# A change to a kernel

A Trainium2 kernel in raw Bass. Each change is traced through the code before it is run; then its result is given, and at the end why.

## The inputs

From the reference program:

~~~python
kernel_name = 'mk_cond_resid_d2_seqx_r8_f7ff6c'
~~~

The reference program's inputs, by name, type and shape:

~~~text
x: float32 [128, 32, 512]
itok_B_78_3631: int32 [128]
itok_B_2_6: int32 [128]
L0_cond_log_dt: float32 [32]
L0_cond_C: float32 [32, 64, 2]
L0_cond_log_A_real: float32 [32, 64]
L0_cond_A_imag: float32 [32, 64]
L0_cond_D: float32 [32]
L1_cond_W_gate: float32 [1376, 512]
L1_cond_W_up: float32 [1376, 512]
L1_cond_W_down: float32 [512, 1376]
L1_cond_A_gate: float32 [1, 16, 16, 512]
L1_cond_B_gate: float32 [1, 16, 1376, 16]
L1_cond_A_up: float32 [1, 16, 16, 512]
L1_cond_B_up: float32 [1, 16, 1376, 16]
L1_cond_A_down: float32 [1, 16, 16, 1376]
L1_cond_B_down: float32 [1, 16, 512, 16]
~~~

## The kernel

This version passes the check below. Parts that the changes do not touch are left out, as marked.

~~~python
from contextlib import ExitStack
import concourse.bass as bass
from concourse import mybir
F32 = mybir.dt.float32
F16 = mybir.dt.float16
I32 = mybir.dt.int32
ALU = mybir.AluOpType
ACT = mybir.ActivationFunctionType
P = 128
NB, NH, NL = 128, 32, 512
NST = 64
FF = 1376
R = 16
NAD = 16
KL = NL // P
FT = (FF + P - 1) // P
FLAST = FF - (FT - 1) * P
FH0 = 6 * P
FH1 = FF - FH0
FHS = [FH0, FH1]
CA, CC = 16, 32
KROW = NL + P
NW = 2 * KL * FF + FT * NL
WD0 = 2 * KL * FF
WCH = WD0 // NH
TB = 8
NT = NB // TB
TOK = TB * NH
Q = TOK // P
assert WD0 % NH == 0 and WCH <= NL
S_X, S_W, S_T, S_ACT, S_T2 = 8.0, 256.0, 4.0, 4.0, 2.0
G_SCALE = S_X * S_W
O_SCALE = S_ACT * S_W
assert S_T * S_W == 0.5 * G_SCALE and S_T2 * S_W == 0.5 * O_SCALE
TWO_PI = 6.283185307179586
PI_HI = 6.28125
PI_LO = TWO_PI - PI_HI
INV_HI = 0.15915493667125702
INV_LO = 1 / TWO_PI - INV_HI
TURN = 6.283185
LN2 = 0.6931471805599453
LN2_HI = 0.693145751953125
LN2_LO = LN2 - LN2_HI
MAGIC = 12582912.0
EXP_C = [1 / 5040, 1 / 720, 1 / 120, 1 / 24, 1 / 6, 0.5, 1.0, 1.0]
NLA = 2 * KL * R * NAD // 4
NLB = FF // 2
OFF_B = 4 * NLA
OFF_AD = OFF_B + 8 * NLB
NLD = 4 * FT * R
OFF_BD = OFF_AD + 4 * NLD
def build(nc, xt, wall, lora, par, dvec, length, adapter, out):
    ctx = ExitStack()
    with ctx:
        def sb(name, shape, dt):
            return ctx.enter_context(nc.sbuf_tensor(name, shape, dt))
        def sem(name):
            return ctx.enter_context(nc.semaphore(name))
        krev = nc.dram_tensor("krev", [NH, KROW], F32, kind="Internal").ap()
        a_scr = nc.dram_tensor("a_scr", [NAD, P, 2, 2 * KL * R], F16, kind="Internal").ap()
        b_scr = nc.dram_tensor("b_scr", [NAD, 3, R, 2, FF], F16, kind="Internal").ap()
        ad_scr = nc.dram_tensor("ad_scr", [NAD, P, 2, FT * R], F16, kind="Internal").ap()
        bd_scr = nc.dram_tensor("bd_scr", [NAD, 2, R, 2, NL], F16, kind="Internal").ap()
        w_hi = sb("w_hi", [P, NW], F16)
        w_lo = sb("w_lo", [P, NW], F16)
        x1 = sb("x1", [P, KL, NH, NB], F32)
        up_lora = sb("up_lora", [P, 4 * 2 * FF], F16)
# ... lines 68 to 74 left out
        wring = sb("wring", [P, 4, NL], F32)
# ... lines 76 to 96 left out
        NE = CA + CC + 1
        NX = NH * NE
        def tmp(i, n0, shape):
            n = 1
            for s in shape:
                n *= s
            v = wf[i][:, n0:n0 + n]
            if len(shape) == 2:
                v = v.rearrange("p (a b) -> p a b", a=shape[0])
            return v
# ... lines 107 to 118 left out
        lags = wf[1][:, at1:at1 + NE]
        ioti = wf[1][:, at1 + 64:at1 + 64 + KL * NB]
        leni = wf[1][:, at1 + 64 + KL * NB:at1 + 64 + KL * NB + NB].bitcast(I32)
        lenf = wf[1][:, at1 + 64 + KL * NB + NB:at1 + 64 + KL * NB + 2 * NB]
        at1 += 64 + KL * NB + 2 * NB
        zrow = wf[1][0:NH, at1:at1 + P]
        onehot = wf[1][0:1, at1 + P:at1 + P + CA]
# ... lines 126 to 128 left out
        def col(n=NH):
            s0[0] += n
            assert small0 + s0[0] <= NW // 2
            return wf[1][:, small0 + s0[0] - n:small0 + s0[0]]
        params = col(5 * NH)
# ... lines 134 to 137 left out
        a_re, d_re, d_im, e_re, e_im, w_re, w_im, den, ct_re, ct_im, u1, u2, coef_p, coef_q = \
            [col() for _ in range(14)]
        ps = ctx.enter_context(nc.psum_tensor("ps", [P, 8, 512], F32))
        s_par = sem("s_par")
        s_x = sem("s_x")
        s_pool = sem("s_pool")
        s_v = sem("s_v")
        s_a = sem("s_a")
        s_k = sem("s_k")
        s_kd = sem("s_kd")
        assert FT % 2 == 1
        HB = 4
        HT = 8
        SPLIT, SPLIT_FIRST = ((1, 3), 5), ((4, 6), 7)
        AD_AT = 6
        SPLIT_AT = {2: (0, 1), 3: (2,), 4: (3, 4), 5: (5,), 6: (6,), 7: (7, 8), 8: (9,), 9: (10,)}
        BD_AT = (2, 6)
        assert NH // HT * 2 == 8
        s_s = [sem(f"s_s{i}") for i in range(HB)]
        s_r = sem("s_r")
        s_w = [sem(f"s_w{i}") for i in range(HB)]
        s_y = sem("s_y")
        s_ym = sem("s_ym")
        s_x1 = sem("s_x1")
        s_wh = sem("s_wh")
        s_wl = sem("s_wl")
        s_ai = [sem(f"s_ai{i}") for i in range(4)]
        s_ah0 = sem("s_ah0")
        s_al0 = sem("s_al0")
        s_as = sem("s_as")
        s_bi = [sem(f"s_bi{i}") for i in range(2)]
# ... lines 169 to 197 left out
        s_al = sem("s_al")
# ... lines 199 to 206 left out
        def wait(eng, s, v):
            if not isinstance(v, int) or v > 0:
                eng.wait_ge(s, v)
        block = ctx.enter_context(nc.Block())
        NPAR = 4
        def parts(flat, n):
            return flat[:, 0:2 * n].bitcast(F32), flat[:, 2 * n:3 * n], flat[:, 3 * n:4 * n]
        def piece_a(i):
            return parts(up_lora[:, 2 * FF * i:2 * FF * (i + 1)], NLA)
        def piece_b(blk):
            return parts(up_lora[:, 2 * FF * blk:2 * FF * (blk + 1)], NLB)
        def piece_ad():
            return parts(ad_buf[:].rearrange("p b e k r -> p (b e k r)"), NLD)
        def piece_bd():
            return parts(down_lora[:, :], NL)
        V_STEP = {}
        V_KSB = [0]
        G_STEP = {"exp": 22, "mag": 23, "fac2": 24}
        def vector_part_a(dve, v):
            n = [0]
            def step(ins, name=None):
                n[0] += 1
                ins.then_inc(s_v, 1)
                dve.wait_ge(s_v, n[0])
                if name:
                    V_STEP[name] = n[0]
            def exp_poly(x, k, r, p, o):
                step(v.tensor_scalar(k, x, 1 / LN2, -125.0, ALU.mult, ALU.max))
                step(v.tensor_scalar(k, k, 126.0, MAGIC, ALU.min, ALU.add))
                step(v.tensor_scalar(k, k, MAGIC, None, ALU.subtract))
                step(v.scalar_tensor_tensor(r, k, -LN2_HI, x, ALU.mult, ALU.add))
                step(v.scalar_tensor_tensor(r, k, -LN2_LO, r, ALU.mult, ALU.add))
                step(v.tensor_scalar(p, r, EXP_C[0], None, ALU.mult))
                for c in EXP_C[1:-1]:
                    step(v.scalar_tensor_tensor(p, p, c, r, ALU.add, ALU.mult))
                step(v.tensor_scalar(o.bitcast(I32), k, 127.0, 8388608.0, ALU.add, ALU.mult))
                step(v.scalar_tensor_tensor(o, p, 1.0, o, ALU.add, ALU.mult))
            def bc(x, m):
                return x.unsqueeze(2).to_broadcast([x.shape[0], NH, m])
# ... lines 246 to 281 left out
            step(v.tensor_tensor(u2, e_re, a_im, ALU.mult))
            step(v.tensor_tensor(u1, u1, u2, ALU.subtract))
            step(v.tensor_tensor(w_im, u1, den, ALU.mult))
            step(v.tensor_tensor(u1, c_re, w_re, ALU.mult))
            step(v.tensor_tensor(u2, c_im, w_im, ALU.mult))
            step(v.tensor_tensor(ct_re, u1, u2, ALU.subtract))
            step(v.tensor_tensor(u1, c_re, w_im, ALU.mult))
            step(v.tensor_tensor(u2, c_im, w_re, ALU.mult))
# ... lines 290 to 298 left out
            step(v.tensor_tensor(g1, g1, mag_t[:, :, FAC1], ALU.mult), "factors")
            step(v.tensor_copy(lenf, leni))
            step(v.tensor_tensor(mask, lenf.unsqueeze(1).to_broadcast([P, KL, NB]),
                                 ioti.rearrange("p (k b) -> p k b", k=KL), ALU.is_gt))
            step(v.memset(pair_sel[:], 0.0))
            for b in range(4):
                step(v.memset(pair_sel[32 * b:32 * b + 32, b % 2:b % 2 + 1], 1.0))
            dve.wait_ge(s_k, 1)
            step(v.tensor_copy(ksb[0:CA, 0:16].rearrange("p h c -> p (h c)"), ps[0:CA, 4, :]))
            V_KSB[0] = n[0]
        @block.vector
        def _(dve):
            v = nc.vector
            vector_part_a(dve, v)
            def head(h, j):
                dve.wait_ge(s_y, h + 1)
                v.tensor_tensor(ym[:, j % 2, :], ps[:, j % 2, :], mask.rearrange("p k b -> p (k b)"),
                                ALU.mult).then_inc(s_ym, 1)
                dve.wait_ge(s_wh, h + 1)
                v.scalar_tensor_tensor(w_lo[:, bass.ds(h * WCH, WCH)], wring[:, j % HB, 0:WCH], S_W,
                                       w_hi[:, bass.ds(h * WCH, WCH)], ALU.mult, ALU.subtract).then_inc(s_wl, 1)
                xs = x1[:, :, bass.ds(h, 1), :].rearrange("p k a b -> p k (a b)")
                dve.wait_ge(s_ym, h + 1)
                v.tensor_tensor(xs, xs, ym[:, j % 2, :].rearrange("p (k b) -> p k b", k=KL),
                                ALU.add).then_inc(s_x1, 1)
            def piece_b_lo(g, blk):
                raw, hi, lo = piece_b(blk)
                dve.wait_ge(s_bh, g * 2 + blk + 1)
                v.scalar_tensor_tensor(lo, raw, S_W, hi, ALU.mult, ALU.subtract).then_inc(s_bl, 1)
            def piece_ad_lo(g):
                raw, hi, lo = piece_ad()
                dve.wait_ge(s_adh, g + 1)
                v.scalar_tensor_tensor(lo, raw, S_W, hi, ALU.mult, ALU.subtract).then_inc(s_adl, 1)
            def heads(g, first):
                b_at, ad_at = SPLIT_FIRST if first else SPLIT
                for j in range(HT):
                    head(g * HT + j, j)
                    if j in b_at:
                        piece_b_lo(g, b_at.index(j))
                    if j == ad_at:
                        piece_ad_lo(g)
# ... lines 340 to 344 left out
            def stage_lo(t, par):
                dve.wait_ge(s_xh, t + 1)
                for k in range(KL):
                    v.scalar_tensor_tensor(xstage[:, par, 1, k].rearrange("p b h -> p h b"),
                                           x1[:, k, :, bass.ds(t * TB, TB)], S_X,
                                           xstage[:, par, 0, k].rearrange("p b h -> p h b"),
                                           ALU.mult, ALU.subtract).then_inc(s_xl, 1)
            def lora_pairs(t):
                dve.wait_ge(s_ta, t + 1)
# ... lines 354 to 363 left out
                v.scalar_tensor_tensor(val[:, :, 1, :], sel[:], 1.0, val[:, :, 0, :], ALU.mult,
                                       ALU.subtract).then_inc(s_val, 1)
                dve.wait_ge(s_val, t * 3 + 3)
                wait(dve, s_tp, t)
# ... lines 368 to 370 left out
            def lora_down(t):
                dve.wait_ge(s_d, (t + 1) * FT)
                wait(dve, s_t2p, t)
                for b in range(4):
                    rows = slice(32 * b, 32 * b + 32)
                    v.tensor_scalar(t2[rows, :, 2 * R * b:2 * R * b + R], ps[rows, 4:6, R * b:R * b + R],
                                    S_T2 / O_SCALE, None, ALU.mult).then_inc(s_t2h, 1)
                dve.wait_ge(s_t2h, (t + 1) * 4)
                for b in range(4):
                    rows = slice(32 * b, 32 * b + 32)
                    v.scalar_tensor_tensor(t2[rows, :, 2 * R * b + R:2 * R * (b + 1)],
                                           ps[rows, 4:6, R * b:R * b + R], S_T2 / O_SCALE,
                                           t2[rows, :, 2 * R * b:2 * R * b + R],
                                           ALU.mult, ALU.subtract).then_inc(s_t2, 1)
            def down_turned(t):
                dve.wait_ge(s_t2p, t + 1)
                wait(dve, s_acc, t)
                v.tensor_copy(t2a[:], ps[:, 6, 0:P].bitcast(F16).rearrange("p (q n) -> p q n", q=Q))\
                    .then_inc(s_t2a, 1)
            def evacuate(t):
                dve.wait_ge(s_acc, t + 1)
                wait(dve, s_out, t * 16)
                v.tensor_scalar(out_sb[:, 1, :], ps[:, 3, :], 1 / O_SCALE, None, ALU.mult).then_inc(s_ev1, 1)
            def block_act(t, par, m):
                n = t * FT + m
                turn = (par + m) % 2
                rows = slice(0, min(P, FF - m * P))
                dve.wait_ge(s_sg, n + 1)
                v.scalar_tensor_tensor(af[rows, turn], ps[rows, turn, TOK:2 * TOK], S_ACT / G_SCALE,
                                       sg[rows, turn], ALU.mult, ALU.mult).then_inc(s_af, 1)
                dve.wait_ge(s_ah, n + 1)
                v.tensor_tensor(act_hl[rows, m, 1], af[rows, turn], act_hl[rows, m, 0],
                                ALU.subtract).then_inc(s_al, 1)
            def piece_bd_lo(i):
                raw, hi, lo = piece_bd()
                dve.wait_ge(s_bdh, i + 1)
                v.scalar_tensor_tensor(lo, raw, S_W, hi, ALU.mult, ALU.subtract).then_inc(s_bdl, 1)
            def down_lo(m):
                dve.wait_ge(s_wh, NH + m + 1)
                v.scalar_tensor_tensor(w_lo[:, WD0 + m * NL:WD0 + (m + 1) * NL], wring[:, m % HB, :], S_W,
                                       w_hi[:, WD0 + m * NL:WD0 + (m + 1) * NL], ALU.mult,
                                       ALU.subtract).then_inc(s_wl, 1)
            def tile(t, par, first, last):
                for m in range(FT):
                    block_act(t, par, m)
                    if first and m in BD_AT:
                        piece_bd_lo(BD_AT.index(m))
                    for d in SPLIT_AT.get(m, ()) if first else ():
                        down_lo(d)
                    if m == 0 and not first:
                        lora_down(t - 1)
                    if m == 1 and not first:
                        down_turned(t - 1)
                    if m == 2 and not first:
                        evacuate(t - 1)
                    if m == 3 and not last:
                        stage_lo(t + 1, 1 - par)
                    if m == 6 and not last:
                        lora_pairs(t + 1)
            stage_lo(0, 0)
            lora_pairs(0)
            tile(0, 0, True, False)
            with dve.Fori(0, (NT - 2) // 2) as g:
                tile(g * 2 + 1, 1, False, False)
# ... lines 435 to 438 left out
            evacuate(NT - 1)
        @block.scalar
        def _(act):
            s = nc.scalar
            def piece_a_hi(i):
                raw, hi, _ = piece_a(i)
                act.wait_ge(s_ai[i], 16)
                s.activation(hi, raw, ACT.Copy, scale=S_W).then_inc(s_ah0, 1)
                act.wait_ge(s_ah0, 2 * i + 1)
                s.activation(raw, raw, ACT.Copy, scale=S_W).then_inc(s_ah0, 1)
            def piece_b_hi(g, blk, first):
                raw, hi, _ = piece_b(blk)
                act.wait_ge(s_bi[blk], 16 * (g + 1))
                if not first:
                    act.wait_ge(s_bs[blk], 16 * 3 * g)
                s.activation(hi, raw, ACT.Copy, scale=S_W).then_inc(s_bh, 1)
            def piece_ad_hi(g, first):
                raw, hi, _ = piece_ad()
                act.wait_ge(s_adi, 16 * (g + 1))
                if not first:
                    act.wait_ge(s_ads, 16 * 2 * g)
                s.activation(hi, raw, ACT.Copy, scale=S_W).then_inc(s_adh, 1)
            top, low = slice(0, NST), slice(NST, 2 * NST)
            act.wait_ge(s_pool, 14)
            act.wait_ge(s_v, V_STEP["theta"])
            s.activation(sin_t[:, :, 0:CA + 1], theta[:, :, 0:CA + 1], ACT.Sin, scale=-TURN).then_inc(s_a, 1)
            act.wait_ge(s_v, V_STEP["abs_1"])
            s.activation(cos_t[:, :, 0:CA + 1], abs_t[:, :, 0:CA + 1], ACT.Sin, bias=half_pi[:, 0:1],
                         scale=-TURN).then_inc(s_a, 1)
            s.activation(sin_t[low, :, FAC2], theta[low, :, FAC2], ACT.Sin, scale=-TURN).then_inc(s_a, 1)
            act.wait_ge(s_v, V_STEP["abs_2"])
            s.activation(sin_t[top, :, FAC2], abs_t[top, :, FAC2], ACT.Sin, bias=half_pi[top, 0:1],
                         scale=-TURN).then_inc(s_a, 1)
            act.wait_ge(s_g, G_STEP["mag"])
            s.activation(mag_t, mag_t, ACT.Exp).then_inc(s_a, 1)
            for i in range(4):
                piece_a_hi(i)
            def head(g, j, first):
                h = g * HT + j
                act.wait_ge(s_s[j % HB], 16 * (2 * g + j // HB + 1))
                if not first:
                    act.wait_ge(s_y, h - 1)
                s.activation(toep[:, j % 2, :], s_ring[:, j % HB, ::-1], ACT.Copy).then_inc(s_r, 1)
                act.wait_ge(s_w[j % HB], 16 * (2 * g + j // HB + 1))
                s.activation(w_hi[:, bass.ds(h * WCH, WCH)], wring[:, j % HB, 0:WCH], ACT.Copy, scale=S_W)\
                    .then_inc(s_wh, 1)
            def heads(g, first):
                b_at, ad_at = SPLIT_FIRST if first else SPLIT
                for j in range(HT):
                    head(g, j, first and j < 2)
                    if j in b_at:
                        piece_b_hi(g, b_at.index(j), first)
                    if j == ad_at:
                        piece_ad_hi(g, first)
            act.wait_ge(s_k, 1)
            s.activation(ksb[0:CA, 16:32].rearrange("p h c -> p (h c)"), ps[0:CA, 5, :], ACT.Copy).then_inc(s_a, 1)
            act.wait_ge(s_kd, 32)
            heads(0, True)
            with act.Fori(1, NH // HT) as g:
                heads(g, False)
            def stage_hi_first():
                for h0, h1 in ((0, NH - HT), (NH - HT, NH)):
                    act.wait_ge(s_x1, h1)
                    last = s.activation(xstage[:, 0, 0, :, :, h0:h1].rearrange("p k b h -> p k h b"),
                                        x1[:, :, h0:h1, 0:TB], ACT.Copy, scale=S_X)
                last.then_inc(s_xh, 1)
            def stage_hi(t, par):
                wait(act, s_acc, t - 1)
                s.activation(xstage[:, par, 0].rearrange("p k b h -> p k h b"),
                             x1[:, :, :, bass.ds(t * TB, TB)], ACT.Copy, scale=S_X).then_inc(s_xh, 1)
            def pairs_turned(t, par):
                act.wait_ge(s_tp, t + 1)
                wait(act, s_gu, (t - 1) * FT)
                s.activation(t_mov[0:3 * 2 * R, par].rearrange("p g q n -> p (g q n)"),
                             ps[0:3 * 2 * R, 6, 0:2 * P].bitcast(F16), ACT.Copy).then_inc(s_tm, 1)
            def evacuate(t):
                act.wait_ge(s_acc, t + 1)
                wait(act, s_out, t * 16)
                s.activation(out_sb[:, 0, :], ps[:, 2, :], ACT.Copy, scale=1 / O_SCALE).then_inc(s_ev0, 1)
            def block_act(t, par, m):
                n = t * FT + m
                turn = (par + m) % 2
                rows = slice(0, min(P, FF - m * P))
                act.wait_ge(s_gu, n + 1)
                wait(act, s_af, n - 1)
                s.activation(sg[rows, turn], ps[rows, turn, 0:TOK], ACT.Silu, scale=1 / G_SCALE).then_inc(s_sg, 1)
                act.wait_ge(s_af, n + 1)
                wait(act, s_d, n + 1 - FT)
                s.activation(act_hl[rows, m, 0], af[rows, turn], ACT.Copy).then_inc(s_ah, 1)
            def piece_bd_hi(i):
                raw, hi, _ = piece_bd()
                act.wait_ge(s_bdi, 16 * (i + 1))
                wait(act, s_bds, 16 * 4 * i)
                s.activation(hi, raw, ACT.Copy, scale=S_W).then_inc(s_bdh, 1)
            def down_hi(m):
                act.wait_ge(s_w[m % HB], 16 * (NH // HB + m // HB + 1))
                s.activation(w_hi[:, WD0 + m * NL:WD0 + (m + 1) * NL], wring[:, m % HB, :], ACT.Copy,
                             scale=S_W).then_inc(s_wh, 1)
            def tile(t, par, first, last):
                for m in range(FT):
                    block_act(t, par, m)
                    if first and m in BD_AT:
                        piece_bd_hi(BD_AT.index(m))
                    for d in SPLIT_AT.get(m, ()) if first else ():
                        down_hi(d)
                    if m == 2 and not first:
                        evacuate(t - 1)
                    if m == 3 and not last:
                        stage_hi(t + 1, 1 - par)
                    if m == 8 and not last:
                        pairs_turned(t + 1, 1 - par)
            stage_hi_first()
            pairs_turned(0, 0)
            tile(0, 0, True, False)
            with act.Fori(0, (NT - 2) // 2) as g:
                tile(g * 2 + 1, 1, False, False)
                tile(g * 2 + 2, 0, False, False)
            tile(NT - 1, 1, False, True)
            evacuate(NT - 1)
        @block.tensor
        def _(pe):
            mm = nc.tensor.matmul
            pe.wait_ge(s_v, V_STEP["factors"])
            pe.wait_ge(s_g, G_STEP["fac2"])
            for h in range(NH):
                c0 = CC * (h % 16)
                mm(ps[0:CA, 4 + h // 16, c0:c0 + CC], g1[:, h, :], fac2[:, h, :],
                   start=(h % 16 == 0), stop=False, skip_group_check=True)
            for i in range(2):
# ... lines 568 to 570 left out
            def head(h, j, first):
                pe.wait_ge(s_r, h + 1)
                if not first:
                    pe.wait_ge(s_ym, h - 1)
                for lk in range(KL):
                    for mk in range(lk + 1):
                        last = mm(ps[:, j % 2, lk * P:(lk + 1) * P], toep[:, j % 2, (lk - mk) * P:(lk - mk + 1) * P],
                                  x1[:, mk, bass.ds(h, 1), :].rearrange("p a b -> p (a b)"),
                                  start=(mk == 0), stop=(mk == lk))
                last.then_inc(s_y, 1)
            pe.wait_ge(s_x, 16 * (NH // HB))
            for j in range(HB):
                head(j, j, j < 2)
            with pe.Fori(1, NH // HB) as g:
                for j in range(HB):
                    head(g * HB + j, j, False)
            def lora_a(t, par):
                if not (isinstance(t, int) and t == 0):
                    pe.wait_ge(s_xl, (t + 1) * KL)
                pe.wait_ge(s_ga, 16 * TB * (t + 1))
                wait(pe, s_tt, t * 2)
                if isinstance(t, int) and t == 0:
                    pe.wait_ge(s_wl, NH)
                for q in range(Q):
                    for k in range(KL):
                        if isinstance(t, int) and t == 0:
                            pe.wait_ge(s_xl, k + 1)
                        for xe, ae in ((0, 0), (0, 1), (1, 0)):
                            last = mm(ps[:, 7, q * P:(q + 1) * P],
                                      xstage[:, par, xe, k, 4 * q:4 * q + 4, :].rearrange("p b h -> p (b h)"),
                                      a_buf[:, 4 * q:4 * q + 4, ae, k, :],
                                      start=(k == 0 and xe == 0 and ae == 0), stop=(k == KL - 1 and xe == 1))
                last.then_inc(s_ta, 1)
            def turn_pairs(t):
                pe.wait_ge(s_tt, (t + 1) * 2)
                wait(pe, s_t2a, t - 1)
                for g in range(2):
                    for q in range(Q):
                        last = nc.tensor.transpose(ps[0:3 * 2 * R, 6, (g * Q + q) * 64:(g * Q + q) * 64 + 64].bitcast(F16),
                                                   tt[:, q * 2 + g].rearrange("p j n -> p (j n)"), ident[:])
                last.then_inc(s_tp, 1)
            def gate_up(t, par, m, between=None):
                n = t * FT + m
                turn = (par + m) % 2
                f = min(P, FF - m * P)
                wait(pe, s_af, n - 1)
                half = 1 if m * P >= FH0 else 0
                fo = m * P - half * FH0
                for g in range(2):
                    o = ps[0:f, turn, g * TOK:(g + 1) * TOK]
                    for k in range(KL):
                        c0 = (g * KL + k) * FF + m * P
                        for we, xe in ((0, 0), (0, 1), (1, 0)):
                            w = (w_hi, w_lo)[we]
                            mm(o, w[:, c0:c0 + f], xstage[:, par, xe, k].rearrange("p b h -> p (b h)"),
                               start=(k == 0 and we == 0 and xe == 0), stop=False)
                    if m == 0 and g == 0:
                        if between is not None:
                            between()
                        pe.wait_ge(s_tm, t + 1)
                    if g == 0 and m * P in (0, FH0):
                        pe.wait_ge(s_gb[half], 16 * TB * (t + 1))
                    for j in range(4):
                        last = mm(ps[0:f, turn, g * TOK + 64 * j:g * TOK + 64 * j + 64],
                                  b_half[half][0:3 * 2 * R, j, g, fo:fo + f],
                                  t_mov[0:3 * 2 * R, par, g, j // 2, 64 * (j % 2):64 * (j % 2) + 64],
                                  start=False, stop=(j == 3))
                last.then_inc(s_gu, 1)
            def down(t, m):
                kf = min(P, FF - m * P)
                pe.wait_ge(s_al, t * FT + m + 1)
                if isinstance(t, int) and t == 0:
                    pe.wait_ge(s_wl, NH + m + 1)
                if m == 0:
                    pe.wait_ge(s_gad, 16 * TB * (t + 1))
                    wait(pe, s_ev0, t)
                    wait(pe, s_ev1, t)
                    wait(pe, s_t2, t * 4)
                for q in range(Q):
                    w = slice(WD0 + m * NL, WD0 + (m + 1) * NL)
                    for ae, we in ((0, 0), (0, 1), (1, 0)):
                        a = act_hl[0:kf, m, ae, q * P:(q + 1) * P]
                        first = m == 0 and ae == 0 and we == 0
                        mm(ps[:, 2 + q, :], a, (w_hi, w_lo)[we][0:kf, w], start=first, stop=False)
                        last = mm(ps[:, 4 + q, 0:4 * R], a, ad_buf[0:kf, 4 * q:4 * q + 4, we, m, :],
                                  start=first, stop=(m == FT - 1 and ae == 1))
                last.then_inc(s_d, 1)
            def turn_down(t):
                pe.wait_ge(s_t2, (t + 1) * 4)
                wait(pe, s_tm, t + 1)
                for q in range(Q):
                    last = nc.tensor.transpose(ps[:, 6, q * 64:q * 64 + 64].bitcast(F16), t2[:, q, :], ident[:])
                last.then_inc(s_t2p, 1)
            def finish(t, par):
                pe.wait_ge(s_t2a, t + 1)
                pe.wait_ge(s_gbd, 16 * TB * (t + 1))
                for q in range(Q):
                    for e in range(2):
                        mm(ps[:, 2 + q, :], t2a[:, q, :], bd_buf[:, q, e, :], start=False, stop=False)
                    for k in range(KL):
                        for e in range(2):
                            last = mm(ps[:, 2 + q, k * P:(k + 1) * P], xstage[:, par, e, k, 4 * q:4 * q + 4, :].rearrange("p b h -> p (b h)"),
                                      ident_x[:], start=False, stop=(k == KL - 1 and e == 1))
                last.then_inc(s_acc, 1)
            def tile(t, par, first, last):
                for m in range(FT):
                    gate_up(t, par, m, (lambda: turn_pairs(0)) if first and m == 0 else None)
                    if not first:
                        if m == 0:
                            down(t - 1, FT - 1)
                        if m == 1:
                            turn_down(t - 1)
                        if m == 2:
                            finish(t - 1, 1 - par)
                    if m == 6 and not last:
                        lora_a(t + 1, 1 - par)
                    if m == 8 and not last:
                        turn_pairs(t + 1)
                    for d in (DOWN_AT_0 if first else DOWN_AT).get(m, ()):
                        down(t, d)
            DOWN_AT_0 = {8: (0, 1, 2, 3, 4), 9: (5, 6, 7), 10: (8, 9)}
            DOWN_AT = {4: (0, 1, 2), 5: (3, 4), 6: (5,), 7: (6,), 8: (7,), 9: (8,), 10: (9,)}
            lora_a(0, 0)
            tile(0, 0, True, False)
            with pe.Fori(0, (NT - 2) // 2) as g:
                tile(g * 2 + 1, 1, False, False)
                tile(g * 2 + 2, 0, False, False)
            tile(NT - 1, 1, False, True)
            down(NT - 1, FT - 1)
            turn_down(NT - 1)
            finish(NT - 1, 1)
        @block.sync
        def _(sp):
            sp.dma_start(params, par).then_inc(s_par, 16)
            sp.dma_start(dval, dvec.unsqueeze(0)).then_inc(s_par, 16)
            sp.dma_start(leni, length.partition_broadcast(P)).then_inc(s_par, 16)
            sp.dma_start(adapter_sb[:], adapter).then_inc(s_par, 16)
            for i in range(4):
                sp.dma_start(piece_a(i)[0], lora[:, NLA * i:NLA * (i + 1)]).then_inc(s_ai[i], 16)
            for q in range(NH // HB):
                sp.dma_start(x1[:, :, q * HB:(q + 1) * HB, :],
                             xt[:, q].rearrange("p k (h b) -> p k h b", h=HB)).then_inc(s_x, 16)
            def indices(t):
                return [sp.value_load(adapter_sb[:, bass.ds(t * TB + j, 1)], min_val=0, max_val=NAD - 1)
                        for j in range(TB)]
            def fetch_a(t, idx):
                wait(sp, s_ta, t)
                for j, a in enumerate(idx):
                    sp.dma_start(a_buf[:, j].rearrange("p e k n -> p e (k n)"),
                                 a_scr[bass.ds(a, 1)].squeeze(0)).then_inc(s_ga, 16)
            def strip_load(h, slot, first):
                if not first:
                    sp.wait_ge(s_r, h - HB + 1)
                sp.dma_start(s_ring[:, slot, :], strip(h)).then_inc(s_s[slot], 16)
            def weight_load(h, slot, first):
                if not first:
                    sp.wait_ge(s_wl, h - HB + 1)
                sp.dma_start(wring[:, slot, 0:WCH], wall[:, bass.ds(h * WCH, WCH)]).then_inc(s_w[slot], 16)
            def strip(h):
                return bass.AP(krev.tensor, h * KROW, [[1, P], [1, NL]])
            def load_b(g, blk, first):
                src = lora[:, bass.ds(g * NLB + OFF_B + 4 * NLB * blk, NLB)]
                if not first:
                    sp.wait_ge(s_bl, g * 2 + blk - 1)
                sp.dma_start(piece_b(blk)[0], src).then_inc(s_bi[blk], 16)
            def store_b(g, blk):
                _, hi, lo = piece_b(blk)
                col = g * NLB
                sp.wait_ge(s_bl, g * 2 + blk + 1)
                for e, src in ((2, lo), (1, hi), (0, hi)):
                    dst = bass.AP(b_scr.tensor, col + (24 * blk + e) * R * 2 * FF,
                                  [[3 * R * 2 * FF, 8], [2 * FF, R], [1, NLB]])
                    sp.dma_start(dst, src).then_inc(s_bs[blk], 16)
            def load_ad(g, first):
                src = lora[:, bass.ds(g * NLD + OFF_AD, NLD)]
                if not first:
                    sp.wait_ge(s_adl, g)
                sp.dma_start(piece_ad()[0], src).then_inc(s_adi, 16)
            def store_ad(g):
                _, hi, lo = piece_ad()
                row = g * (4 * P * 2 * FT * R)
                sp.wait_ge(s_adl, g + 1)
                for e, src in ((1, lo), (0, hi)):
                    dst = bass.AP(ad_scr.tensor, row + e * FT * R, [[2 * FT * R, P], [P * 2 * FT * R, 4], [1, FT * R]])
                    sp.dma_start(dst, src.rearrange("p (a n) -> p a n", a=4)).then_inc(s_ads, 16)
            def store_a():
                for i in range(4):
                    sp.wait_ge(s_al0, i + 1)
                    for e, src in enumerate(piece_a(i)[1:]):
                        sp.dma_start(a_scr[4 * i:4 * i + 4, :, e, :].rearrange("a p n -> p a n"),
                                     src.rearrange("p (a n) -> p a n", a=4)).then_inc(s_as, 16)
# ... lines 762 to 780 left out
            sp.wait_ge(s_pool, 1)
            sp.dma_start(krev[:, NL:KROW], zrow).then_inc(s_kd, 16)
            sp.wait_ge(s_par, 16 * NPAR)
            adapters = indices(0)
            sp.wait_ge(s_v, V_KSB[0])
            sp.wait_ge(s_a, 6)
            sp.dma_start(krev[:, 0:NL].rearrange("h (a c) -> a h c", a=CA), ksb[0:CA]).then_inc(s_kd, 16)
            sp.wait_ge(s_kd, 32)
            heads(0, True)
# ... lines 790 to 796 left out
            def fetch_b(t, idx, half, prev):
                if prev:
                    sp.wait_ge(s_gu, (t - 1) * FT + (FH0 // P if half == 0 else FT))
                f0 = FH0 * half
                for j, a in enumerate(idx):
                    r0 = 3 * R * (j % 2)
                    sp.dma_start(b_half[half][r0:r0 + 3 * R, j // 2],
                                 b_scr[bass.ds(a, 1), :, :, :, f0:f0 + FHS[half]]
                                 .rearrange("a e r g f -> (a e r) g f")).then_inc(s_gb[half], 16)
            def fetch_ad(t, idx, prev):
                if prev:
                    sp.wait_ge(s_d, t * FT)
                else:
                    sp.wait_ge(s_ads, 16 * 2 * 4)
                for j, a in enumerate(idx):
                    sp.dma_start(ad_buf[:, j].rearrange("p e k n -> p e (k n)"),
                                 ad_scr[bass.ds(a, 1)].squeeze(0)).then_inc(s_gad, 16)
            def fetch_bd(t, idx, prev):
                if prev:
                    sp.wait_ge(s_acc, t)
                else:
                    sp.wait_ge(s_bds, 16 * 4 * 2)
                for j, a in enumerate(idx):
                    r0 = 2 * R * (j % 4)
                    sp.dma_start(bd_buf[r0:r0 + 2 * R, j // 4],
                                 bd_scr[bass.ds(a, 1)].rearrange("a e r g f -> (a e r) g f")).then_inc(s_gbd, 16)
            def load_down(m):
                sp.wait_ge(s_wl, NH + m + 1 - HB)
                sp.dma_start(wring[:, m % HB, :], wall[:, WD0 + m * NL:WD0 + (m + 1) * NL])\
                    .then_inc(s_w[m % HB], 16)
            def store(t):
                sp.wait_ge(s_ev0, t + 1)
                sp.wait_ge(s_ev1, t + 1)
                sp.dma_start(out[bass.ds(t * TOK, TOK), :].rearrange("(q p) n -> p q n", q=Q), out_sb[:])\
                    .then_inc(s_out, 16)
            fetch_b(0, adapters, 0, False)
            store_ad(NH // HT - 1)
            for m in range(HB):
                load_down(m)
            fetch_b(0, adapters, 1, False)
            second = indices(1)
            fetch_a(1, second)
            for m in range(HB, 7):
                load_down(m)
            fetch_ad(0, adapters, False)
            for m in range(7, FT):
                load_down(m)
            fetch_b(1, second, 0, True)
            fetch_bd(0, adapters, False)
            fetch_b(1, second, 1, True)
            fetch_ad(1, second, True)
            fetch_bd(1, second, True)
            with sp.Fori(2, NT) as t:
                idx = indices(t)
                store(t - 2)
                fetch_a(t, idx)
                fetch_b(t, idx, 0, True)
                fetch_b(t, idx, 1, True)
                fetch_ad(t, idx, True)
                fetch_bd(t, idx, True)
            store(NT - 2)
            store(NT - 1)
            sp.wait_ge(s_out, 16 * NT)
        @block.gpsimd
        def _(pool):
            g = nc.gpsimd
# ... lines 863 to 867 left out
            g.memset(lags[:, STEP:STEP + 1], 1.0).then_inc(s_pool, 1)
            g.iota(ioti.rearrange("p (k b) -> p k b", k=KL), [[P, KL], [0, NB]], base=0, channel_multiplier=1,
                   allow_small_or_imprecise_dtypes=True).then_inc(s_pool, 1)
            g.memset(onehot, 0.0).then_inc(s_pool, 1)
# ... lines 872 to 882 left out
            def step(ins):
                steps[0] += 1
                ins.then_inc(s_g, 1)
                pool.wait_ge(s_g, steps[0])
# ... lines 887 to 898 left out
            step(g.tensor_tensor(eg_o, eg_p, eg_o, ALU.mult))
            assert steps[0] == G_STEP["exp"], steps
            step(g.tensor_tensor(mag_t, d_re.unsqueeze(2).to_broadcast([P, NH, NE]),
                                 lags.unsqueeze(1).to_broadcast([P, NH, NE]), ALU.mult))
            pool.wait_ge(s_a, 5)
            step(g.tensor_tensor(fac2, mag_t[:, :, FAC2], sin_t[:, :, FAC2], ALU.mult))
            for i in range(4):
                raw, hi, lo = piece_a(i)
                pool.wait_ge(s_ah0, 2 * (i + 1))
                g.tensor_tensor(lo, raw, hi, ALU.subtract).then_inc(s_al0, 1)
            pool.wait_ge(s_y, NH)
            for i in range(2):
                wait(pool, s_bds, 16 * 4 * i)
                pool.dma_start(piece_bd()[0], lora[:, OFF_BD + i * NL:OFF_BD + (i + 1) * NL]).then_inc(s_bdi, 16)
                pool.wait_ge(s_bdl, i + 1)
                _, hi, lo = piece_bd()
                for d in range(2):
                    for e, src in enumerate((hi, lo)):
                        pool.dma_start(bd_scr[8 * i:8 * i + 8, d, :, e, :], src).then_inc(s_bds, 16)
def kernel(x, itok_B_78_3631, itok_B_2_6, L0_cond_log_dt, L0_cond_C, L0_cond_log_A_real, L0_cond_A_imag, L0_cond_D,
           L1_cond_W_gate, L1_cond_W_up, L1_cond_W_down, L1_cond_A_gate, L1_cond_B_gate, L1_cond_A_up,
           L1_cond_B_up, L1_cond_A_down, L1_cond_B_down):
    import numpy as np
    import concourse.bacc as bacc
    from concourse.bass_utils import run_bass_kernel_spmd
    def arr(a):
        return np.asarray(a)
    xt = arr(x).transpose(2, 1, 0).reshape(KL, P, NH // 4, 4 * NB).transpose(1, 2, 0, 3)
    wall = np.zeros((P, NW), np.float32)
    for g, w in enumerate((L1_cond_W_gate, L1_cond_W_up)):
        wall[:, g * KL * FF:(g + 1) * KL * FF] = arr(w).T.reshape(KL, P, FF).transpose(1, 0, 2).reshape(P, KL * FF)
    wd = np.zeros((FT * P, NL), np.float32)
    wd[:FF] = arr(L1_cond_W_down).T
    wall[:, WD0:] = wd.reshape(FT, P, NL).transpose(1, 0, 2).reshape(P, FT * NL)
    a_gu = np.stack([arr(L1_cond_A_gate)[0], arr(L1_cond_A_up)[0]])
    a_gu = a_gu.reshape(2, NAD, R, KL, P).transpose(4, 1, 3, 0, 2).reshape(P, 4, NLA)
    parts = [a_gu[:, i] for i in range(4)]
    b_t = [arr(b)[0].transpose(0, 2, 1).reshape(NAD * R, FF) for b in (L1_cond_B_gate, L1_cond_B_up)]
    parts += [b_t[gu][blk * P:(blk + 1) * P] for blk in range(2) for gu in range(2)]
    ad = np.zeros((NAD, R, FT * P), np.float32)
    ad[:, :, :FF] = arr(L1_cond_A_down)[0]
    ad = ad.reshape(NAD, R, FT, P).transpose(3, 0, 2, 1).reshape(P, 4, 4 * FT * R)
    bd = arr(L1_cond_B_down)[0].transpose(0, 2, 1).reshape(2, P, NL)
    parts += [ad[:, i] for i in range(4)] + [bd[0], bd[1]]
    c = arr(L0_cond_C)
    par = [np.broadcast_to(arr(L0_cond_log_dt), (NST, NH)), arr(L0_cond_log_A_real).T, arr(L0_cond_A_imag).T,
           c[:, :, 0].T, c[:, :, 1].T]
    par = np.tile(np.concatenate(par, axis=1), (2, 1))
    ins = {
        "xt": xt, "wall": wall, "lora": np.concatenate(parts, axis=1),
        "par": par, "dvec": arr(L0_cond_D),
        "length": arr(itok_B_78_3631), "adapter": arr(itok_B_2_6).reshape(1, NB),
    }
    nc = bacc.Bacc("TRN2", target_bir_lowering=False, num_devices=1)
    arrays, aps = {}, {}
    for name, a in ins.items():
        a = np.ascontiguousarray(a)
        arrays[name] = a
        aps[name] = nc.dram_tensor(name, a.shape, mybir.dt.from_np(a.dtype), kind="ExternalInput").ap()
    y = nc.dram_tensor("y", (NB * NH, NL), F32, kind="ExternalOutput").ap()
    build(nc, out=y, **aps)
    r = run_bass_kernel_spmd(nc, [arrays], core_ids=[0])
    return r.results[0]["y"].reshape(NB, NH, NL)
~~~

## The check

Each version is built for the chip and then run in the instruction-level simulator with its race detector on. The run must end, and the outputs must be finite and agree with the reference within bounds. A version can fail by a data race, a semaphore race, a deadlock, NaN or inf, wrong values, a read of memory that it has not written, or a refusal by the build. The simulator fills memory that was never written with NaN and refuses most reads of bytes that still belong to an earlier tile.

## Change 1, to the kernel above

~~~diff
--- before.py
+++ after.py
@@ -22,12 +22,17 @@
 KROW = NL + P
 NW = 2 * KL * FF + FT * NL
 WD0 = 2 * KL * FF
-WCH = WD0 // NH
+WM = 2 * KL * P
+EARLY = 8
+WCH = EARLY * WM // NH
+LATE = [(c, min(NL, WD0 - c)) for c in range(EARLY * WM, WD0, NL)]
+N_GU = len(LATE)
+LATE += [(WD0 + m * NL, NL) for m in range(FT)]
 TB = 8
 NT = NB // TB
 TOK = TB * NH
 Q = TOK // P
-assert WD0 % NH == 0 and WCH <= NL
+assert EARLY * WM % NH == 0 and WCH <= NL
 S_X, S_W, S_T, S_ACT, S_T2 = 8.0, 256.0, 4.0, 4.0, 2.0
 G_SCALE = S_X * S_W
 O_SCALE = S_ACT * S_W
@@ -150,7 +155,9 @@
         HT = 8
         SPLIT, SPLIT_FIRST = ((1, 3), 5), ((4, 6), 7)
         AD_AT = 6
-        SPLIT_AT = {2: (0, 1), 3: (2,), 4: (3, 4), 5: (5,), 6: (6,), 7: (7, 8), 8: (9,), 9: (10,)}
+        SPLIT_AT = {1: (0,), 2: (1, 2), 3: (3,), 4: (4, 5), 5: (6, 7), 6: (8,), 7: (9, 10), 8: (11, 12), 9: (13, 14),
+                    10: (15, 16)}
+        assert sorted(i for c in SPLIT_AT.values() for i in c) == list(range(len(LATE)))
         BD_AT = (2, 6)
         assert NH // HT * 2 == 8
         s_s = [sem(f"s_s{i}") for i in range(HB)]
@@ -311,12 +318,12 @@
             v = nc.vector
             vector_part_a(dve, v)
             def head(h, j):
+                dve.wait_ge(s_wh, h + 1)
+                v.scalar_tensor_tensor(w_lo[:, bass.ds(h * WCH, WCH)], wring[:, j % HB, 0:WCH], S_W,
+                                       w_hi[:, bass.ds(h * WCH, WCH)], ALU.mult, ALU.subtract).then_inc(s_wl, 1)
                 dve.wait_ge(s_y, h + 1)
                 v.tensor_tensor(ym[:, j % 2, :], ps[:, j % 2, :], mask.rearrange("p k b -> p (k b)"),
                                 ALU.mult).then_inc(s_ym, 1)
-                dve.wait_ge(s_wh, h + 1)
-                v.scalar_tensor_tensor(w_lo[:, bass.ds(h * WCH, WCH)], wring[:, j % HB, 0:WCH], S_W,
-                                       w_hi[:, bass.ds(h * WCH, WCH)], ALU.mult, ALU.subtract).then_inc(s_wl, 1)
                 xs = x1[:, :, bass.ds(h, 1), :].rearrange("p k a b -> p k (a b)")
                 dve.wait_ge(s_ym, h + 1)
                 v.tensor_tensor(xs, xs, ym[:, j % 2, :].rearrange("p (k b) -> p k b", k=KL),
@@ -405,10 +412,10 @@
                 raw, hi, lo = piece_bd()
                 dve.wait_ge(s_bdh, i + 1)
                 v.scalar_tensor_tensor(lo, raw, S_W, hi, ALU.mult, ALU.subtract).then_inc(s_bdl, 1)
-            def down_lo(m):
-                dve.wait_ge(s_wh, NH + m + 1)
-                v.scalar_tensor_tensor(w_lo[:, WD0 + m * NL:WD0 + (m + 1) * NL], wring[:, m % HB, :], S_W,
-                                       w_hi[:, WD0 + m * NL:WD0 + (m + 1) * NL], ALU.mult,
+            def late_lo(i):
+                c0, n = LATE[i]
+                dve.wait_ge(s_wh, NH + i + 1)
+                v.scalar_tensor_tensor(w_lo[:, c0:c0 + n], wring[:, i % HB, 0:n], S_W, w_hi[:, c0:c0 + n], ALU.mult,
                                        ALU.subtract).then_inc(s_wl, 1)
             def tile(t, par, first, last):
                 for m in range(FT):
@@ -416,7 +423,7 @@
                     if first and m in BD_AT:
                         piece_bd_lo(BD_AT.index(m))
                     for d in SPLIT_AT.get(m, ()) if first else ():
-                        down_lo(d)
+                        late_lo(d)
                     if m == 0 and not first:
                         lora_down(t - 1)
                     if m == 1 and not first:
@@ -530,17 +537,17 @@
                 act.wait_ge(s_bdi, 16 * (i + 1))
                 wait(act, s_bds, 16 * 4 * i)
                 s.activation(hi, raw, ACT.Copy, scale=S_W).then_inc(s_bdh, 1)
-            def down_hi(m):
-                act.wait_ge(s_w[m % HB], 16 * (NH // HB + m // HB + 1))
-                s.activation(w_hi[:, WD0 + m * NL:WD0 + (m + 1) * NL], wring[:, m % HB, :], ACT.Copy,
-                             scale=S_W).then_inc(s_wh, 1)
+            def late_hi(i):
+                c0, n = LATE[i]
+                act.wait_ge(s_w[i % HB], 16 * (NH // HB + i // HB + 1))
+                s.activation(w_hi[:, c0:c0 + n], wring[:, i % HB, 0:n], ACT.Copy, scale=S_W).then_inc(s_wh, 1)
             def tile(t, par, first, last):
                 for m in range(FT):
                     block_act(t, par, m)
                     if first and m in BD_AT:
                         piece_bd_hi(BD_AT.index(m))
                     for d in SPLIT_AT.get(m, ()) if first else ():
-                        down_hi(d)
+                        late_hi(d)
                     if m == 2 and not first:
                         evacuate(t - 1)
                     if m == 3 and not last:
@@ -614,12 +621,14 @@
                 turn = (par + m) % 2
                 f = min(P, FF - m * P)
                 wait(pe, s_af, n - 1)
+                if isinstance(t, int) and t == 0 and m >= EARLY:
+                    pe.wait_ge(s_wl, NH + sum(c < (m + 1) * WM for c, _ in LATE[:N_GU]))
                 half = 1 if m * P >= FH0 else 0
                 fo = m * P - half * FH0
                 for g in range(2):
                     o = ps[0:f, turn, g * TOK:(g + 1) * TOK]
                     for k in range(KL):
-                        c0 = (g * KL + k) * FF + m * P
+                        c0 = m * WM + (g * KL + k) * f
                         for we, xe in ((0, 0), (0, 1), (1, 0)):
                             w = (w_hi, w_lo)[we]
                             mm(o, w[:, c0:c0 + f], xstage[:, par, xe, k].rearrange("p b h -> p (b h)"),
@@ -640,7 +649,7 @@
                 kf = min(P, FF - m * P)
                 pe.wait_ge(s_al, t * FT + m + 1)
                 if isinstance(t, int) and t == 0:
-                    pe.wait_ge(s_wl, NH + m + 1)
+                    pe.wait_ge(s_wl, NH + N_GU + m + 1)
                 if m == 0:
                     pe.wait_ge(s_gad, 16 * TB * (t + 1))
                     wait(pe, s_ev0, t)
@@ -688,7 +697,7 @@
                         turn_pairs(t + 1)
                     for d in (DOWN_AT_0 if first else DOWN_AT).get(m, ()):
                         down(t, d)
-            DOWN_AT_0 = {8: (0, 1, 2, 3, 4), 9: (5, 6, 7), 10: (8, 9)}
+            DOWN_AT_0 = {9: (0, 1, 2, 3), 10: (4, 5, 6, 7, 8, 9)}
             DOWN_AT = {4: (0, 1, 2), 5: (3, 4), 6: (5,), 7: (6,), 8: (7,), 9: (8,), 10: (9,)}
             lora_a(0, 0)
             tile(0, 0, True, False)
@@ -820,10 +829,10 @@
                     r0 = 2 * R * (j % 4)
                     sp.dma_start(bd_buf[r0:r0 + 2 * R, j // 4],
                                  bd_scr[bass.ds(a, 1)].rearrange("a e r g f -> (a e r) g f")).then_inc(s_gbd, 16)
-            def load_down(m):
-                sp.wait_ge(s_wl, NH + m + 1 - HB)
-                sp.dma_start(wring[:, m % HB, :], wall[:, WD0 + m * NL:WD0 + (m + 1) * NL])\
-                    .then_inc(s_w[m % HB], 16)
+            def load_late(i):
+                c0, n = LATE[i]
+                sp.wait_ge(s_wl, NH + i + 1 - HB)
+                sp.dma_start(wring[:, i % HB, 0:n], wall[:, c0:c0 + n]).then_inc(s_w[i % HB], 16)
             def store(t):
                 sp.wait_ge(s_ev0, t + 1)
                 sp.wait_ge(s_ev1, t + 1)
@@ -831,16 +840,16 @@
                     .then_inc(s_out, 16)
             fetch_b(0, adapters, 0, False)
             store_ad(NH // HT - 1)
-            for m in range(HB):
-                load_down(m)
+            for i in range(HB):
+                load_late(i)
             fetch_b(0, adapters, 1, False)
             second = indices(1)
             fetch_a(1, second)
-            for m in range(HB, 7):
-                load_down(m)
+            for i in range(HB, 11):
+                load_late(i)
             fetch_ad(0, adapters, False)
-            for m in range(7, FT):
-                load_down(m)
+            for i in range(11, len(LATE)):
+                load_late(i)
             fetch_b(1, second, 0, True)
             fetch_bd(0, adapters, False)
             fetch_b(1, second, 1, True)
@@ -925,8 +934,10 @@
         return np.asarray(a)
     xt = arr(x).transpose(2, 1, 0).reshape(KL, P, NH // 4, 4 * NB).transpose(1, 2, 0, 3)
     wall = np.zeros((P, NW), np.float32)
-    for g, w in enumerate((L1_cond_W_gate, L1_cond_W_up)):
-        wall[:, g * KL * FF:(g + 1) * KL * FF] = arr(w).T.reshape(KL, P, FF).transpose(1, 0, 2).reshape(P, KL * FF)
+    gu = np.stack([arr(w).T.reshape(KL, P, FF).transpose(1, 0, 2) for w in (L1_cond_W_gate, L1_cond_W_up)], axis=1)
+    for m in range(FT):
+        block = gu[..., m * P:(m + 1) * P].reshape(P, -1)
+        wall[:, m * WM:m * WM + block.shape[1]] = block
     wd = np.zeros((FT * P, NL), np.float32)
     wd[:FF] = arr(L1_cond_W_down).T
     wall[:, WD0:] = wd.reshape(FT, P, NL).transpose(1, 0, 2).reshape(P, FT * NL)
~~~

### Trace

1. Hunks in order.
   - Constants: WM = 2·4·128 = 1024, EARLY·WM = 8192, WCH = 256. LATE starts are 8192, 8704, 9216, 9728, 10240, 10752 (last width 256), so N_GU = 6. The 11 down chunks follow, giving 17 entries.
   - SPLIT_AT is redistributed: indices 0..16 over m = 1..10, with (15, 16) at m = 10.
   - DVE `head`: the `w_lo` write moves ahead of the `s_y` wait.
   - `down_lo`, `down_hi` and `load_down` become `late_lo`, `late_hi` and `load_late` (wring, w_hi, w_lo, s_w, s_wh, s_wl).
   - `gate_up`: new wait on s_wl, new weight index.
   - `down`: the s_wl threshold becomes NH+N_GU+m+1.
   - DOWN_AT_0 is later: 0..3 at m = 9, 4..9 at m = 10.
   - SP: load ranges become 0..3, 4..10, 11..16.
   - Host: `wall` is repacked by m block.

2. Layout. `gu` has shape (P, 2, KL, FF). Block m flattens to columns `(g*KL+k)*width`, placed at `m * WM`. For m = 10 the width is 96, giving 768 columns at 10240..11008, which ends exactly at WD0. `c0 = m * WM + (g * KL + k) * f` uses f = 128 or 96 and matches. The heads write 32·256 = 8192 columns, blocks 0..7. Late chunks 0..5 cover 8192..11008 with no gap. Values are consistent.

3. Ring slots. `load_late(i)` waits `s_wl >= NH + i + 1 - HB`. For i = 0 that is 29, so head 28, the last user of slot 0, is done. For i = 4 it is 33, late 0 done. For i = 16 it is 45, late 12 done. The s_w target `16 * (NH // HB + i // HB + 1)` gives 144 for i = 0 and 208 for i = 16. Slot 0 has 8 head loads plus late 0, 4, 8, 12, 16, that is 13·16 = 208. The next load in a slot is issued only after s_wl of the previous one, which follows ACT's wait. No two loads of one semaphore are in flight together.

4. Does the moved `w_lo` write overwrite scratch in `wf[1]` that is still being read, such as `zrow` read by the krev DMA? DVE waits `s_wh >= h + 1`. ACT increments s_wh only after `act.wait_ge(s_kd, 32)`, which covers both krev DMAs. PE's reads of g1 and fac2 come before s_k, and DVE waited `s_k` 1 earlier (the exact increment is in lines left out). The order therefore holds without s_y. Some scratch names sit in lines left out, but the head region has only shrunk and the late region is written later than before.

5. Does the reorder make a cycle in the heads? DVE head h waits for ACT head h, which waits `s_y >= h - 1`, i.e. PE head h-2. That head waits s_ym h-3, from DVE head h-4. All of these lie earlier. SP weight loads need s_wl h-3, which now comes sooner. No cycle from the printed lines; SP `heads` is left out.

6. `gate_up` waits in tile 0. For m < 8 the weights are covered by `pe.wait_ge(s_wl, NH)` in `lora_a(0, 0)`. m = 8: starts below 9216 are 2, so NH+2, late 0 and 1. m = 9: NH+4. m = 10: starts below 11264 are 6, so NH+6. Late 5 is produced by DVE at m = 4, so every wait can be met before PE gets there. Covered.

7. Deadlock in tile 0.
   - After m = 9, PE runs down 0..3. down(0,3) needs s_wl NH+10, late 9, which DVE does at m = 7. It also needs s_gad, from `fetch_ad(0)`, issued after load_late(10), whose wait is NH+7, late 6, done at m = 5.
   - After m = 10, down 4..9 need up to NH+16, late 15. DVE does it after block_act(0,10), which needs only gate_up(0,10), already issued on PE. load_late(15) needs NH+12, late 11 at m = 8.
   - load_late(16) needs NH+13, late 12 at m = 8. `fetch_b(1, second, 0, True)` needs s_gu 6.
   - ACT's `wait(act, s_d, n + 1 - FT)` at n = 10 is 0, and no wait is emitted.
   No cycle.

8. Which `down` call covers down chunk 10 in tile 0? DOWN_AT_0 lists 0..9 only. down(0,10) runs in the next tile at m = 0: `down(t - 1, FT - 1)`. That tile is `tile(g * 2 + 1, 1, False, False)` inside `pe.Fori`, so t-1 is an expression in the loop register, not a Python int.
   The guard `if isinstance(t, int) and t == 0:` is then false and `pe.wait_ge(s_wl, NH + N_GU + m + 1)` is not emitted. The greatest s_wl value PE has waited for is the one in down(0,9): NH+16, late 15. Chunk 10 is late 16, value NH+17.

9. Can another wait cover late 16? Before its reads down(0,10) emits only `pe.wait_ge(s_al, t * FT + m + 1)`, value 11; its `m == 0` waits do not apply.
   - In the version before, SPLIT_AT had `9: (10,)`, so DVE did chunk 10 before block_act(0,10). The s_al increment to 11 came later in the strict FIFO of VectorE and carried the order.
   - Now in `tile`, `block_act(t, par, m)` at m = 10 increments s_al to 11 first, and then the loop does `late_lo(15)` and `late_lo(16)`. s_al = 11 says nothing about late 16.

10. Remaining waits on PE between down(0,9) and down(0,10) come from gate_up(1,0), n = 11.
    - `wait(pe, s_af, n - 1)` is 10, an older DVE instruction.
    - s_tm ≥ 2 comes from ACT `pairs_turned(1, ...)` at m = 8, before late_hi(15) and late_hi(16) at m = 10.
    - s_gb[0] ≥ 256 comes from SP's fetch_b(1, half 0). SP had waited s_wl only to NH+13 in load_late(16), and a DMA issue orders no ACT or DVE work that consumes that load.
    - s_wl NH+16 orders late_lo(15). DVE's wait for s_wh NH+16 there covers late_hi(15) and not late_hi(16).
    Nothing orders ACT's write of `w_hi[:, 16128:16640]` or DVE's write of `w_lo[:, 16128:16640]` before PE's reads `(w_hi, w_lo)[we][0:kf, w]` with `w = slice(WD0 + 10 * NL, WD0 + 11 * NL)`. This is a read-after-write hazard on SBUF across engines.

11. The later tiles: finish(0) and turn_down(0) depend on s_t2 from DVE `lora_down(0)`, which is after late_lo(16), but both are issued on PE after down(0,10), so they come too late to help. From down(1,10) on, the chunk is complete. wring use against `out_sb` raises nothing, as these are distinct names in the printed lines.

12. Weighing: layout, ring, thresholds and progress close. The unordered pair in steps 8 to 10 is present on every schedule. In time, PE has the rest of down 4..9 and the whole of gate_up(1,0) ahead, so late 16 has probably landed and the values would be right. Stale or unwritten bytes are thus less likely to be met than the race detector's report of the unordered w_hi or w_lo access. The forecast is a data race at down(0,10) in the first trip of PE's loop.

Verdict before the run: it fails with a data race (chance of passing: 5 in 100).

### Result

The version failed with a data race.

~~~text
RaceCondition: Single-core race (core 0)
READ(w_hi) without proper synchronization with prior op WRITE(w_hi) which is Activation instruction #136, but this READ is only synchronized with Activation instructions through #135.
Prior Instruction I-1252 : ACT Activation wait:S[s_w0]>=208 out=[dt.float16@w_hi_set+16128:[[16640, 128], [1, 512]]] in=[dt.float32@wring_set:[[2048, 128], [1, 512]], 0, 256, 0] func=ActivationFunctionType.Copy  update:S[s_wh]++1
Current Instruction I-2478 :  PE Matmult wait:S[s_al]>=R[PE_tmp_2475] out=[dt.float32@ps_set+1024:[[4096, 128], [1, 512]]] in=[dt.float16@w_hi_set+16128:[[16640, 96], [1, 512]], dt.float16@act_hl_set+5120:[[5632, 96], [1, 128]]] start_tensor_calc=False stop_tensor_calc=False tile_size=(128, 128) tile_position=(0, 0) 
~~~

## Trying a fix

Steps 8 to 10 found it: Activation #136 is `late_hi(16)`, writing `w_hi` from 16128, and I-2478 is `down(0, FT - 1)`. That call needs `s_wl` at 49; admitting `m == FT - 1` past the integer guard supplies it and keeps the new `SPLIT_AT`.

~~~diff
--- before.py
+++ after.py
@@ -649,5 +649,5 @@
                 kf = min(P, FF - m * P)
                 pe.wait_ge(s_al, t * FT + m + 1)
-                if isinstance(t, int) and t == 0:
+                if m == FT - 1 or (isinstance(t, int) and t == 0):
                     pe.wait_ge(s_wl, NH + N_GU + m + 1)
                 if m == 0:
~~~

At `m == FT - 1` the wait is `s_wl` at 49, the last increment, by `late_lo(16)`, which itself waited for `late_hi(16)`; both halves are ordered. Later trips find 49 already reached. The new risk is a deadlock, but `late_lo(16)` needs only `gate_up(0, 10)`, issued earlier on PE, and load 16. A second fault in left-out scratch lines remains possible but unlikely. Chance of passing: 90 in 100.

The patched version passed the check.

The pass bears out that the missing `s_wl` wait was the fault; the patched version was not run on a chip. The patch cures it and takes back no part of the change. It gives up PE running `down(0, FT - 1)` ahead of `late_lo(16)` and repeats an already met wait in later tiles. Moving entries 15 and 16 together to `m = 9` in `SPLIT_AT` would also order it, untested, at the cost of part of the new placement. Entry 16 alone must not move: `late_lo(16)` would then wait for `s_wh` at 49 ahead of DVE's `block_act(0, 10)`, while `late_hi(15)`, which would bring that count, stands on ACT behind a wait for `s_af` at 11 from that same `block_act(0, 10)`, a deadlock.

## Why change 1 failed

The Trainium skill's architecture overview gives the rule: engines run their own streams in parallel and are ordered only by semaphores. Before the change, `9: (10,)` placed the down chunk ahead of `block_act(0, 10)`, so DVE's in-order queue let the `s_al` wait cover it, although the guard dropped the `s_wl` wait there too. A chip has the same hazard; whether stale bytes would be read depends on timing and is not run.

The trace in hindsight. The forecast was right. Step 8 decided it, by seeing that the `isinstance` guard drops the wait when `down(0, 10)` is reached from inside the loop; steps 9 and 10 showed that the waits left stop short of entry 16. In step 3 the target of 208 for i = 16 is confirmed by the message's `S[s_w0]>=208`. Its "No two loads of one semaphore are in flight together" follows, for the head loads, from the printed wait in `weight_load`, but the calls of `weight_load` are in SP lines left out. Steps 4 and 5 also rested partly on left-out lines, and so did step 11 on `out_sb`, whose declaration is not printed. The patched version's simulator pass supports the findings of sound values in step 2 and of no deadlock in step 7.

To carry over. When work is moved later on a producing engine, check each consumer that was covered only by another semaphore's place in that engine's order, above all a consumer inside a register loop where a guard such as `isinstance(t, int) and t == 0` emits no wait.
